# A change to a kernel

A Trainium2 kernel in Tile for eight cores. Each change is traced through the code before it is run; then its result is given, and at the end why.

## The inputs

From the reference program:

~~~python
kernel_name = 'mk_hybrid_d1_jaxref_r8_64bb93'
~~~

The reference program's inputs, by name, type and shape, before any split over the cores:

~~~text
L0_attn_a_x: bfloat16 [8, 512, 128]
L0_attn_a_Wq: bfloat16 [128, 128]
L0_attn_a_Wk: bfloat16 [128, 128]
L0_attn_a_Wv: bfloat16 [128, 128]
L0_attn_a_Wb: bfloat16 [16, 128]
L0_attn_a_Wo: bfloat16 [128, 128]
L0_attn_a_conv_q: bfloat16 [128, 4]
L0_attn_a_conv_k: bfloat16 [128, 4]
L0_attn_a_conv_v: bfloat16 [128, 4]
L0_attn_a_o_norm_w: bfloat16 [8]
L0_attn_b_Wq: bfloat16 [128, 128]
L0_attn_b_Wk: bfloat16 [128, 128]
L0_attn_b_Wv: bfloat16 [128, 128]
L0_attn_b_Wo: bfloat16 [128, 128]
L0_attn_b_bo: bfloat16 [128]
L0_ffn_Wg: bfloat16 [128, 8]
L0_ffn_W1: bfloat16 [8, 128, 256]
L0_ffn_W2: bfloat16 [8, 256, 128]
~~~

## The kernel

This version passes the check below.

~~~python
import heapq
import numpy as np
import ml_dtypes
from concourse import mybir
BF = mybir.dt.bfloat16
F32 = mybir.dt.float32
ACT = mybir.ActivationFunctionType
ALU = mybir.AluOpType
def input_shard_spec():
    return {"L0_attn_a_x": (("core_a", "core_b", "hbm"), None, None)}
def _const_tables():
    p = np.arange(128)
    i32 = np.arange(32)
    first = {"ident": np.eye(128)}
    cols = {}
    e16 = np.zeros((128, 128))
    e16[:16] = (np.arange(16)[:, None] == p[None, :] // 8)
    first["e16"] = e16
    cols["blk"] = (p[:, None] // 8 == p[None, :] // 8) * 1.0
    h4 = ((p // 8) % 4)[:, None] == np.arange(4)[None, :]
    cols["mask512"] = np.repeat(h4 * 1.0, 128, axis=1)
    cols["strict_b"] = -1.0 * (i32[None, :] > (p[:, None] % 32))
    low = 1.0 * (i32[None, :] >= (p[:, None] % 32))
    cols["low_x"] = np.concatenate([low * (p[:, None] // 32 == g) for g in range(4)], axis=1)
    cols["nmaskx"] = -cols["blk"]
    cols["maskh"] = ((p // 8) % 4)[:, None] == (np.arange(32) // 8)[None, :]
    cols["blkm"] = cols["blk"] / 8.0
    cols["mask8"] = (p[:, None] // 8 == np.arange(16)[None, :]) * 1.0
    cols["caus"] = 1.0 * (p[None, :] >= p[:, None])
    out = []
    for t in (first, cols):
        off, n = {}, 0
        for k, v in t.items():
            off[k] = (n, v.shape[1])
            n += v.shape[1]
        out.append((np.concatenate(list(t.values()), axis=1).astype(ml_dtypes.bfloat16), off))
    return out
LAZY = []
class Buf:
    def __init__(self, shape, dt, name, space="S", tile=None, avail=0.0, long=False, tag=None, bufs=1, shared=False):
        self.shape, self.dt, self.name, self.space, self.tile, self.avail, self.long = shape, dt, name, space, tile, avail, long
        self.rd, self.wr, self.last = [], [], None
        self.tag, self.bufs, self.shared = tag, bufs, shared
        if space == "S" and tile is None and tag is None:
            LAZY.append(self)
    def __getitem__(self, idx):
        return View(self, ())[idx]
class View:
    def __init__(self, buf, chain, box=None):
        self.buf, self.chain, self.box = buf, chain, box
    def _add(self, item, box=None):
        return View(self.buf, self.chain + (item,), box or self.box)
    def __getitem__(self, idx):
        box = None
        if self.box is None:
            t = idx if isinstance(idx, tuple) else (idx,)
            box = []
            for d, n in enumerate(self.buf.shape):
                if d < len(t):
                    i = t[d]
                    box.append((i, i + 1) if isinstance(i, int) else i.indices(n)[:2])
                else:
                    box.append((0, n))
        return self._add(("i", idx), box)
    def __getattr__(self, name):
        if name.startswith("_"):
            raise AttributeError(name)
        def call(*a, **k):
            return self._add(("c", name, a, k))
        return call
    def real(self):
        v = self.buf.tile
        for it in self.chain:
            v = v[it[1]] if it[0] == "i" else getattr(v, it[1])(*it[2], **it[3])
        return v
def _real(x):
    return x.real() if isinstance(x, View) else x
class Op:
    __slots__ = ("alts", "pre", "succ", "npre", "prio", "bias", "bufs", "slots", "end", "eng", "start", "pe_cost", "idx", "ready", "n", "end0", "tagged", "outn", "cols", "locks")
class Rec:
    def __init__(self, nc):
        self.nc, self.ops, self.group, self.bias = nc, [], None, 0.0
    def add(self, alts, outs, ins, slots=0, cost=0.0):
        if self.group is not None and self.group.alts:
            op = self.group
            old = op.alts[0]
            op.alts = [(old[0], old[1] + [alts[0][1]], old[2] + alts[0][2])]
            op.slots += slots
        else:
            op = self.group if self.group is not None else Op()
            op.alts = [(e, [f], c) for e, f, c in alts]
            op.tagged, op.locks = set(), set()
            op.pre, op.succ, op.bufs, op.slots, op.bias = {}, [], set(), slots, self.bias
            op.idx = len(self.ops)
            op.cols = 0.0
            self.ops.append(op)
        for v, w in [(v, False) for v in ins] + [(v, True) for v in outs]:
            b = v.buf
            box = v.box
            if b.space == "P" and b.tile is None:
                op.bufs.add(b)
            if b.tag is not None:
                op.tagged.add(b)
            if b.shared:
                op.locks.add(b)
            pe = alts[0][0] == "PE"
            whole = b.space == "P" and not b.shared
            last = b.last
            if last is not None and last[1] is op and last[2] == w and last[0] == box:
                continue
            b.last = (box, op, w)
            for obox, o in b.wr:
                if o is not op and ((whole and pe != (o.alts[0][0] == "PE")) or all(s < e2 and s2 < e for (s, e), (s2, e2) in zip(box, obox))):
                    op.pre[o] = 0 if w and not op.pre.get(o, 0) else 1
            if w:
                for obox, o in b.rd:
                    if o is not op and ((whole and pe != (o.alts[0][0] == "PE")) or all(s < e2 and s2 < e for (s, e), (s2, e2) in zip(box, obox))):
                        op.pre.setdefault(o, 0)
                b.wr.append((box, op))
            else:
                b.rd.append((box, op))
        return op
    def grp(self):
        rec = self
        class G:
            def __enter__(s):
                rec.group = Op()
                rec.group.alts = None
            def __exit__(s, *a):
                rec.group = None
        return G()
PE_NS = 0.5
WEIGH = {"DVE": 2.0, "ACT": 0.3}
def order(ops, nbanks, fetch=True):
    raw_lat = {
        ("PE", "PE"): 0.0, ("PE", "ACT"): 197.0, ("PE", "DVE"): 197.0, ("PE", "Pool"): 197.0, ("PE", "SP"): 197.0,
        ("ACT", "ACT"): 145.0, ("ACT", "DVE"): 152.0, ("ACT", "PE"): 188.0, ("ACT", "Pool"): 170.0, ("ACT", "SP"): 150.0,
        ("DVE", "DVE"): 127.0, ("DVE", "ACT"): 128.0, ("DVE", "PE"): 165.0, ("DVE", "Pool"): 157.0, ("DVE", "SP"): 150.0,
        ("Pool", "Pool"): 98.0, ("Pool", "DVE"): 75.0, ("Pool", "ACT"): 75.0, ("Pool", "PE"): 110.0, ("Pool", "SP"): 110.0,
    }
    def lat(a, b, raw):
        if a == b and not raw:
            return 0.0
        return raw_lat[a, b]
    for op in ops:
        op.succ = []
        op.npre = len(op.pre)
        op.ready = {}
        op.end = None
    for op in ops:
        for o in op.pre:
            o.succ.append(op)
    for op in reversed(ops):
        c = min(a[2] for a in op.alts)
        if op.slots:
            c = max(c, op.slots * 14.25)
        best = 0.0
        e = op.alts[0][0]
        for s in op.succ:
            best = max(best, s.n + lat(e, s.alts[0][0], s.pre[op]))
        op.n = best + c
    for op in ops:
        op.prio = op.n + op.bias
    engines = ["PE", "ACT", "DVE", "Pool", "SP"]
    free = {e: 0.0 for e in engines}
    ready = {e: [] for e in engines}
    bank_free = [0.0] * nbanks
    held = {}
    bank_of = {}
    left = {}
    for op in ops:
        for b in op.bufs:
            left[b] = left.get(b, 0) + 1
    seq = []
    slot_pos, block_start = 62, [-1e9, -3650.0]
    def push(op):
        for a in op.alts:
            ready[a[0]].append(op)
    for op in ops:
        if op.npre == 0:
            push(op)
    cache = {}
    ndone = 0
    total = len(ops)
    while ndone < total:
        best = None
        nfree = sorted(bank_free)
        for e in engines:
            cand = None
            for op in ready[e]:
                key = (op.idx, e)
                t0 = cache.get(key)
                if t0 is None:
                    t0 = 0.0
                    for o, raw in op.pre.items():
                        t0 = max(t0, o.end + lat(o.eng, e, raw))
                    t0 = max(t0, op.end0)
                    cache[key] = t0
                t = max(t0, free[e])
                for b in op.locks:
                    o = held.get((b, e != "PE"))
                    if o is not None:
                        t = max(t, o.end + raw_lat[o.eng, e])
                need = [b for b in op.bufs if b not in bank_of]
                if need:
                    k = len(need) + (2 if any(b.long for b in need) else 0)
                    t = max(t, nfree[k - 1] + 150.0)
                if t > 1e11:
                    continue
                if cand is None:
                    cand = [(t, op)]
                else:
                    cand.append((t, op))
            if not cand:
                continue
            tm = min(c[0] for c in cand)
            lim = max(tm, free[e]) + 1.0
            t, op = max((c for c in cand if c[0] <= lim), key=lambda c: c[1].prio)
            if best is None or t < best[0]:
                best = (t, op, e)
        if best is None:
            raise RuntimeError("no unit can start")
        t, op, e = best
        cost = [a for a in op.alts if a[0] == e][0][2]
        if len(op.alts) > 1:
            ch = []
            for a in op.alts:
                t2 = max(cache.get((op.idx, a[0]), t), free[a[0]], t)
                ch.append((t2 + a[2] * (1.0 + WEIGH.get(a[0], 0.0)), t2, a[0], a[2]))
            _, t, e, cost = min(ch, key=lambda c: c[0])
        for b in op.bufs:
            if b not in bank_of:
                i = min(range(nbanks), key=lambda i: bank_free[i])
                bank_of[b] = i
                bank_free[i] = 1e12
        if e == "PE" and op.slots and fetch:
            s = op.slots
            per = cost / s
            cur = t
            while s > 0:
                room = 256 - slot_pos % 256
                k = min(s, room)
                cur += k * per
                s -= k
                slot_pos += k
                if slot_pos % 256 == 0:
                    cur = max(cur, block_start[-1] + 3650.0)
                    block_start.append(cur)
            end = cur
        else:
            end = t + cost
        op.start, op.end, op.eng = t, end, e
        for b in op.locks:
            o = held.get((b, e == "PE"))
            if o is None or o.end < end:
                held[b, e == "PE"] = op
        free[e] = end
        for b in op.bufs:
            left[b] -= 1
            if left[b] == 0:
                bank_free[bank_of[b]] = end
        for a in op.alts:
            ready[a[0]].remove(op)
        seq.append((t, len(seq), op, e, [(b, bank_of[b]) for b in op.bufs]))
        ndone += 1
        for s_ in op.succ:
            s_.npre -= 1
            if s_.npre == 0:
                push(s_)
    seq.sort(key=lambda r: (r[0], r[1]))
    return seq, max(r[2].end for r in seq)
def kernel(tc, ins, outs):
    nc = tc.nc
    out = outs[0]
    P = "L0_attn_a_"
    (tab1, off1), (tab2, off2) = _const_tables()
    ctab1 = nc.inline_tensor(tab1, name="ctab1")
    ctab2 = nc.inline_tensor(tab2, name="ctab2")
    NB = 5
    KEEP_WARM = 36000.0
    R = Rec(nc)
    LAZY.clear()
    with (
        tc.sbuf_pool(name="cst", bufs=1) as cp,
        tc.psum_pool(name="ps", bufs=1) as ps1,
    ):
        nc.scalar.preload_act_table_set("silu_and_others")
        def load(shape, name, src, eng, avail, dt=BF, view=None):
            t = cp.tile(shape, dt, name=name)
            eng.dma_start(out=t[:] if view is None else view(t), in_=src)
            return Buf(shape, dt, name, tile=t, avail=avail)
        def load_x(t, avail):
            return load([128, 128], f"x_in{t}", ins[P + "x"][0, 128 * t:128 * t + 128, :], nc.sync, avail)
        x_in = [load_x(0, 2300), load_x(1, 2600), None, None]
        ct1 = load([128, tab1.shape[1]], "ct1", ctab1[:, :], nc.scalar, 2850)
        wn, cwb = {}, {}
        for i, (k, cv) in enumerate([("Wk", "conv_k"), ("Wq", "conv_q"), ("Wv", "conv_v")]):
            wn[k] = load([128, 128], "n_" + k, ins[P + k][:, :], nc.sync, 3200 + 700 * i)
            cwb[k] = load([128, 128, 4], "cwb_" + k, ins[P + cv][:, :].rearrange("o j -> (o j)").partition_broadcast(128), nc.scalar, 3700 + 700 * i,
                          view=lambda t: t[:].rearrange("p o j -> p (o j)"))
        wb = load([16, 128], "wb", ins[P + "Wb"][:, :], nc.sync, 5200)
        ct2 = load([128, tab2.shape[1]], "ct2", ctab2[:, :], nc.sync, 6700)
        for t in (2, 3):
            x_in[t] = load_x(t, 7000)
        def C(k):
            if k in off1:
                o, n = off1[k]
                return ct1[:, o:o + n]
            o, n = off2[k]
            return ct2[:, o:o + n]
        ident = C("ident")
        wlist = [("aWo", P + "Wo"), ("bWq", "L0_attn_b_Wq"), ("bWk", "L0_attn_b_Wk"), ("bWv", "L0_attn_b_Wv"), ("bWo", "L0_attn_b_Wo")]
        for k, src in wlist:
            wn[k] = load([128, 128], "n_" + k, ins[src][:, :], nc.sync, 8500)
        onw = load([128, 1], "onw", ins[P + "o_norm_w"][:].unsqueeze(0).to_broadcast([16, 8]).unsqueeze(2), nc.sync, 9300)
        wg = load([128, 8], "wg", ins["L0_ffn_Wg"][:, :], nc.sync, 9300)
        bo = load([1, 128], "bo", ins["L0_attn_b_bo"][:].unsqueeze(0), nc.sync, 9300)
        w1 = load([128, 8, 128, 2], "w1", ins["L0_ffn_W1"].rearrange("e d f -> d e f"), nc.sync, 11500,
                  view=lambda t: t[:].rearrange("d e p c -> d e (p c)"))
        w2 = load([128, 8, 2, 128], "w2", ins["L0_ffn_W2"].rearrange("e (p c) d -> p e c d", c=2), nc.sync, 13000)
        eng_of = {"PE": nc.tensor, "ACT": nc.scalar, "DVE": nc.vector, "Pool": nc.gpsimd}
        def views(xs):
            return [x for x in xs if isinstance(x, View)]
        def emit_of(e, m, a, k):
            def go():
                getattr(eng_of[e], m)(*[_real(x) for x in a], **{n: _real(x) for n, x in k.items()})
            return go
        def rec(alts, n_out=1, extra_w=(), extra_r=(), slots=0, cols=0.0):
            e, m, a, k, c = alts[0]
            outs_ = views(a[:n_out]) + views([k.get("accum_out")]) + list(extra_w)
            ins_ = views(a[n_out:]) + views([v for n, v in k.items() if n != "accum_out"]) + list(extra_r)
            op = R.add([(e, emit_of(e, m, a, k), c) for e, m, a, k, c in alts], outs_, ins_, slots=slots)
            av = max([v.buf.avail for v in ins_] + [0.0])
            op.cols += cols
            op.outn = outs_[0].buf.name if outs_ else None
            avail_of[op.idx] = max(avail_of.get(op.idx, 0.0), av)
            return op
        avail_of = {}
        def sb(shape, dt, name, tag=None, bufs=1):
            cnt[0] += 1
            return Buf(shape, dt, f"{name}_{cnt[0]}", tag=tag, bufs=bufs)
        cnt = [0]
        def bank(dt=F32, long=False):
            cnt[0] += 1
            return Buf([128, 512], dt, f"bk{cnt[0]}", space="P", long=long)
        def dve(m, n, *a, rate=1.04, base=67.0, **k):
            return rec([("DVE", m, a, k, base + rate * n)])
        def multi(engines, m, n, *a, rate=1.04, **k):
            alts = []
            for e in engines:
                if e == "DVE":
                    alts.append((e, m, a, k, 67.0 + rate * n))
                else:
                    alts.append((e, m, a, k, 110.0 + (3.0 if m == "tensor_scalar" else 2.16) * n))
            return rec(alts)
        def act(m, n, *a, psum=True, **k):
            return rec([("ACT", m, a, k, (51.0 if psum else 93.0) + n * 0.84)])
        def pool(m, n, *a, rate=2.16, base=110.0, **k):
            return rec([("Pool", m, a, k, base + rate * n)])
        def mm(o, l, r, n, conc=1, **k):
            return rec([("PE", "matmul", (o, l, r), k, max(27.0, n * PE_NS) if conc == 1 else max(7.0, n * PE_NS / conc))], slots=2, cols=n / conc)
        def tr(o, i):
            return rec([("PE", "transpose", (o, i, ident), {}, max(58.0, 128 * PE_NS))], slots=2)
        def copy(n, o, i, psum=True, engines=("ACT",)):
            alts = []
            for e in engines:
                if e == "ACT":
                    alts.append(("ACT", "copy", (o, i), {}, (51.0 if psum else 93.0) + n * 0.84))
                elif e == "DVE":
                    alts.append(("DVE", "tensor_copy", (o, i), {}, 67.0 + n * (1.04 if psum else 0.3)))
                else:
                    alts.append(("Pool", "tensor_copy", (o, i), {}, 110.0 + n * 1.0))
            return rec(alts)
        eps5 = Buf([128, 1], F32, "eps5", tile=cp.tile([128, 1], F32, name="eps5"))
        nc.gpsimd.memset(eps5.tile[:], 1e-5)
        epsn = Buf([128, 1], F32, "epsn", tile=cp.tile([128, 1], F32, name="epsn"))
        nc.gpsimd.memset(epsn.tile[:], 1e-18)
        epso = Buf([128, 1], F32, "epso", tile=cp.tile([128, 1], F32, name="epso"))
        nc.gpsimd.memset(epso.tile[:], 8e-6)
        nhalf = Buf([128, 4], F32, "nhalf", tile=cp.tile([128, 4], F32, name="nhalf"))
        nc.gpsimd.memset(nhalf.tile[:], -0.5)
        def held(name):
            t_ = ps1.tile([128, 512], F32, name=name)
            nc.vector.memset(t_[:, 0:256], 0.0)
            return Buf([128, 512], F32, name, space="P", tile=t_, shared=True)
        accb = held("acc")
        s_ps, kv_ps = accb[:, 0:32], accb[:, 64:208]
        resb = [held(f"res{i}") for i in range(2)]
        res = [resb[t % 2][:, 128 * (t // 2):128 * (t // 2) + 128] for t in range(4)]
        ones = Buf([1, 128], BF, "ones", tile=cp.tile([1, 128], BF, name="ones"))
        nc.gpsimd.memset(ones.tile[:], 1.0)
        xnT = Buf([128, 515], BF, "xnT", tile=cp.tile([128, 515], BF, name="xnT"))
        nc.gpsimd.memset(xnT.tile[:, 0:3], 0.0)
        vps = []
        for t in range(4):
            vps.append(Buf([128, 16, 9], BF, f"vp{t}", tile=cp.tile([128, 16, 9], BF, name=f"vp{t}")))
            nc.gpsimd.memset(vps[t].tile[:], 1.0)
        junk = Buf([128, 512], BF, "junk", tile=cp.tile([128, 512], BF, name="junk"))
        nc.gpsimd.memset(junk.tile[:].bitcast(F32), 0.0)
        def add_res(t, l, r, n=128):
            mm(res[t], l, r, n, start=False, stop=True, skip_group_check=True)
        table = Buf([1], F32, "acttable", tile=0)
        def bc(ap, shape):
            return ap.to_broadcast(shape)
        def c32(ap):
            return ap.rearrange("p (c i) -> p c i", i=32)
        u8 = lambda ap: ap.rearrange("p (u d) -> p u d", d=8)
        G = [slice(32 * g, 32 * g + 32) for g in range(4)]
        def tanh(o, i, n):
            rec([("ACT", "activation", (o, i, ACT.Tanh), dict(scale=0.5), 51 + n * 0.84)], extra_r=[table[0:1]])
        def table_set(name):
            rec([("ACT", "preload_act_table_set", (name,), {}, 1290.0)], extra_w=[table[0:1]])
        def lnexp(o, i, fn, n, psum=True, **k):
            rec([("ACT", "activation", (o, i, fn), k, (51 if psum else 93) + (90 if "bias" in k else 0) + n * 0.84)], extra_r=[table[0:1]])
        def stats(x, mv):
            st_ = sb([128, 6], F32, "st")
            dve("bn_stats", 128, st_[:], x)
            dve("bn_aggr", 6, mv, st_[:])
        def norm_T(x, mv, rs, dst, engines=("DVE",)):
            xn = sb([128, 128], BF, "xn")
            multi(engines, "tensor_scalar", 128, xn[:], x, mv[:, 0:1], rs, rate=1.04, op0=ALU.subtract, op1=ALU.mult)
            tp = bank(BF)
            tr(tp[:, 0:128], xn[:])
            copy(128, dst, tp[:, 0:128], engines=("ACT", "DVE"))
        def ln1(t):
            mv = sb([128, 2], F32, "mv1")
            stats(x_in[t][:], mv[:])
            ve = sb([128, 1], F32, "ve")
            dve("tensor_scalar", 1, ve[:], mv[:, 1:2], 1e-5, None, op0=ALU.add)
            rs = sb([128, 1], F32, "rs1")
            rec([("Pool", "tensor_tensor", (rs[:], ve[:], nhalf[:, 0:1]), dict(op=ALU.pow), 390.0)])
            norm_T(x_in[t][:], mv, rs[:], xnT[:, 3 + 128 * t:131 + 128 * t], ("DVE", "Pool"))
        wc = {}
        def conv_weights(k):
            pw = bank(BF)
            tr(pw[:, 0:128], wn[k][:])
            wc[k] = sb([128, 4, 128], BF, "c_" + k)
            dve("tensor_tensor", 512, wc[k][:], bc(pw[:, 0:128].unsqueeze(1), [128, 4, 128]), cwb[k][:].rearrange("p o j -> p j o"), op=ALU.mult)
        wbe = sb([128, 128], BF, "wbe")
        kq = [sb([128, 4, 2, 32], BF, "kq") for t in range(4)]
        kh = [sb([128, 128], BF, "kh") for t in range(4)]
        vb = [sb([128, 128], BF, "vb") for t in range(4)]
        kqm = [sb([128, 4, 4, 64], BF, "kqm") for t in range(4)]
        kt = [sb([128, 3, 128], BF, "kt") for t in range(4)]
        sil = [sb([128, 3, 128], BF, "sil") for t in range(4)]
        beta = [sb([128, 128], BF, "beta") for t in range(4)]
        def project(t):
            z = bank()
            for i, k in enumerate(("Wk", "Wq", "Wv")):
                with R.grp():
                    for j in range(4):
                        mm(z[:, 128 * i:128 * i + 128], wc[k][:, j, :], xnT[:, 128 * t + j:128 * t + j + 128], 128, start=(j == 0), stop=(j == 3), skip_group_check=True)
            mm(z[:, 384:512], wbe[:], xnT[:, 3 + 128 * t:131 + 128 * t], 128, start=True, stop=True, skip_group_check=True)
            rec([("ACT", "activation", (sil[t][:].rearrange("p a b -> p (a b)"), z[:, 0:384], ACT.Silu), {}, 372.0)], extra_r=[table[0:1]])
            th = sb([128, 128], BF, "th")
            tanh(th[:], z[:, 384:512], 128)
            dve("tensor_scalar", 128, beta[t][:], th[:], 0.5, 0.5, rate=0.26, op0=ALU.mult, op1=ALU.add)
        def norm_tile(t):
            sq = sb([128, 2, 128], BF, "sq")
            dve("tensor_tensor", 256, sq[:], sil[t][:, 0:2, :], sil[t][:, 0:2, :], rate=0.52, op=ALU.mult)
            ss = bank()
            mm(ss[:, 0:256], C("blk"), sq[:].rearrange("p a b -> p (a b)"), 256, start=True, stop=True)
            lg = sb([128, 256], F32, "lg")
            lnexp(lg[:], ss[:, 0:256], ACT.Ln, 256, bias=epsn[:])
            rn = sb([128, 2, 128], F32, "rn")
            lnexp(rn[:].rearrange("p a b -> p (a b)"), lg[:], ACT.Exp, 256, psum=False, scale=-0.5)
            dve("scalar_tensor_tensor", 128, kh[t][:], rn[:, 0, :], 1e6, sil[t][:, 0, :], op0=ALU.min, op1=ALU.mult)
            dve("scalar_tensor_tensor", 128, kq[t][:, :, 1, :], c32(rn[:, 1, :]), 1e6, c32(sil[t][:, 1, :]), op0=ALU.min, op1=ALU.mult)
            dve("tensor_tensor", 128, kq[t][:, :, 0, :], c32(kh[t][:]), c32(beta[t][:]), rate=0.52, op=ALU.mult)
            multi(("DVE", "Pool") if t > 1 else ("DVE",), "tensor_tensor", 1024, kqm[t][:], bc(kq[t][:].rearrange("p c k i -> p c (k i)").unsqueeze(2), [128, 4, 4, 64]),
                  bc(C("mask512").rearrange("p (h b) -> p h b", b=128)[:, :, 0:64].unsqueeze(1), [128, 4, 4, 64]), rate=0.52, op=ALU.mult)
            dve("tensor_tensor", 128, vb[t][:], sil[t][:, 2, :], beta[t][:], rate=0.52, op=ALU.mult)
            dve("transpose", 128, kt[t][:, 0, :], kq[t][:, :, 0, :])
            dve("transpose", 128, kt[t][:, 1, :], vb[t][:])
            dve("transpose", 128, kt[t][:, 2, :], kh[t][:])
        class D:
            pass
        def warm():
            wb_ = bank()
            for i in range(11):
                mm(wb_[:], junk[:, 0:128], junk[:], 512, start=True, stop=True)
            sink = sb([128, 8], F32, "sink")
            copy(8, sink[:], wb_[:, 0:8], engines=("ACT",))
        st = [D() for _ in range(4)]
        def delta_tile(t):
            q, b = t // 2, t % 2
            d = st[t]
            tt = slice(b * 128, (b + 1) * 128)
            B = sb([128, 16, 32], BF, "B", f"B{t}", 2)
            A = sb([128, 16, 48], BF, "AX", f"AX{t}", 2)
            qk = sb([128, 16, 32], BF, "qk")
            d.qk = sb([128, 16, 4, 32], BF, "qkx")
            pool("tensor_copy", 128, A[:, :, 32:40], u8(kt[t][:, 0, :]), rate=1.0)
            pool("tensor_copy", 128, A[:, :, 40:48], u8(kt[t][:, 1, :]), rate=1.0)
            for i in range(2):
                g1 = bank()
                with R.grp():
                    for c in (2 * i, 2 * i + 1):
                        for g in range(4):
                            mm(g1[G[g], (c % 2) * 256:(c % 2) * 256 + 256], kh[t][G[g], c * 32:c * 32 + 32],
                               kqm[t][G[g], c, :, :].rearrange("p h i -> p (h i)"), 256, conc=4, start=True, stop=True)
                v = g1[:].rearrange("p (u k i) -> p u k i", k=2, i=32)
                r = slice(8 * i, 8 * i + 8)
                if t < 2:
                    dve("tensor_tensor", 256, B[:, r, :], v[:, :, 0, :], bc(C("strict_b").unsqueeze(1), [128, 8, 32]), op=ALU.mult)
                else:
                    act("copy", 256, B[:, r, :], v[:, :, 0, :])
                    pool("tensor_tensor", 256, B[:, r, :], B[:, r, :], bc(C("strict_b").unsqueeze(1), [128, 8, 32]), op=ALU.mult)
                act("copy", 256, qk[:, r, :], v[:, :, 1, :])
                dve("transpose", 256, A[:, r, 0:32], B[:, r, :])
                multi(("Pool",), "tensor_tensor", 1024, d.qk[:, r], bc(qk[:, r, :].unsqueeze(2), [128, 8, 4, 32]),
                      bc(C("low_x").rearrange("p (g i) -> p g i", i=32).unsqueeze(1), [128, 8, 4, 32]), rate=0.52, op=ALU.mult)
            for lev in range(4):
                An = sb([128, 16, 48], BF, "AX", f"AX{t}", 2)
                Bn = sb([128, 16, 32], BF, "B", f"B{t}", 2)
                for i in range(2):
                    p = bank()
                    r = slice(i * 8, i * 8 + 8)
                    v = p[:, 0:384].rearrange("p (u k) -> p u k", k=48)
                    for h in range(2):
                        with R.grp():
                            for u in range(4 * h, 4 * h + 4):
                                for g in range(4):
                                    mm(p[G[g], u * 48:u * 48 + 48], B[G[g], 8 * i + u, :], A[G[g], 8 * i + u, :], 48, conc=4, start=True, stop=True)
                    copy(256, An[:, r, 0:32], v[:, :, 0:32])
                    dve("tensor_tensor", 128, An[:, r, 32:48], v[:, :, 32:48], A[:, r, 32:48], op=ALU.add)
                    dve("transpose", 256, Bn[:, r, :], An[:, r, 0:32])
                A, B = An, Bn
            wu = sb([128, 2, 4, 32], BF, "wu")
            p = bank()
            for h in range(4):
                with R.grp():
                    for u in range(4 * h, 4 * h + 4):
                        for g in range(4):
                            mm(p[G[g], u * 16:u * 16 + 16], B[G[g], u, :], A[G[g], u, 32:48], 16, conc=4, start=True, stop=True)
            v = p[:, 0:256].rearrange("p (c h w d) -> p c h w d", h=4, w=2, d=8)
            xv = A[:, :, 32:48].rearrange("p (c h) (w d) -> p c h w d", h=4, w=2)
            for w in range(2):
                dve("tensor_tensor", 128, wu[:, w].rearrange("p c (h d) -> p c h d", h=4), v[:, :, :, w, :], xv[:, :, :, w, :], op=ALU.add)
            pp = bank()
            with R.grp():
                for c in range(4):
                    cc = slice(c * 32, c * 32 + 32)
                    for g in range(4):
                        mm(pp[G[g], 256 + 64 * c:320 + 64 * c], kt[t][G[g], 2, cc], wu[G[g], :, c, :], 64, conc=4, start=True, stop=True)
            with R.grp():
                for u in range(16):
                    mm(pp[:, 0:256].rearrange("p (w u d) -> p w u d", w=2, d=8)[:, :, u, :], d.qk[:, u].rearrange("p g i -> p (g i)"),
                       wu[:, :, u // 4, 8 * (u % 4):8 * (u % 4) + 8], 16, start=True, stop=True)
            pws = sb([128, 4, 2, 32], BF, "pws")
            act("copy", 256, pws[:].rearrange("p c w k -> p (c w k)"), pp[:, 256:512])
            pts = sb([128, 4, 32], BF, "pts")
            dve("transpose", 128, pts[:], pws[:, :, 0, :])
            d.pt = sb([128, 4, 4, 32], BF, "pt")
            multi(("DVE", "Pool"), "tensor_tensor", 512, d.pt[:], bc(pts[:].unsqueeze(2), [128, 4, 4, 32]), bc(C("nmaskx").rearrange("p (g k) -> p g k", k=32).unsqueeze(1), [128, 4, 4, 32]), rate=0.52, op=ALU.mult)
            d.rb = sb([128, 4, 32], BF, "rb")
            multi(("DVE", "Pool"), "tensor_tensor", 128, d.rb[:], pws[:, :, 1, :], bc(C("maskh").unsqueeze(1), [128, 4, 32]), rate=0.52, op=ALU.mult)
            d.ot = sb([128, 256], F32, "ot")
            dve("transpose", 256, d.ot[:], pp[:, 0:256])
            d.qt = sb([128, 4, 32], BF, "qt")
            multi(("DVE", "Pool"), "tensor_tensor", 128, d.qt[:], kq[t][:, :, 1, :], c32(d.ot[:, 0:128]), op=ALU.subtract)
        s_sb = [None]
        sbd = [None]
        def scan_tile(t):
            q, b = t // 2, t % 2
            d = st[t]
            po = bank(long=True)
            for c in range(4):
                cc = 4 * t + c
                if cc > 0:
                    mm(po[:, c * 32:c * 32 + 32], sbd[0][:].rearrange("p h d -> p (h d)"), d.qt[:, c, :], 32, start=True, stop=True)
                if cc < 15:
                    with R.grp():
                        mm(s_ps, ident, d.rb[:, c, :], 32, start=False, stop=True, skip_group_check=True)
                        if cc > 0:
                            mm(s_ps, d.pt[:, c, :, :].rearrange("p g k -> p (g k)"), s_sb[0][:], 32, start=False, stop=True, skip_group_check=True)
                    s_sb[0] = sb([128, 32], BF, "s_sb")
                    copy(32, s_sb[0][:], s_ps, engines=("DVE",))
                    sbd[0] = sb([128, 4, 32], BF, "sbd")
                    pool("tensor_tensor", 128, sbd[0][:], bc(s_sb[0][:].unsqueeze(1), [128, 4, 32]), C("blk").rearrange("p (g k) -> p g k", k=32), op=ALU.mult)
            o = d.ot
            o0 = 160 if t == 0 else 128
            dve("tensor_tensor", 128, o[:, o0:256], o[:, o0:256], po[:, o0 - 128:128], op=ALU.add)
            osq = sb([128, 128], BF, "osq")
            multi(("DVE", "Pool"), "tensor_tensor", 128, osq[:], o[:, 128:256], o[:, 128:256], op=ALU.mult)
            pm = bank()
            mm(pm[:, 0:128], C("blkm"), osq[:], 128, start=True, stop=True)
            lg = sb([128, 128], F32, "olg")
            lnexp(lg[:], pm[:, 0:128], ACT.Ln, 128, bias=epso[:])
            rn = sb([128, 128], F32, "orn")
            lnexp(rn[:], lg[:], ACT.Exp, 128, psum=False, scale=-0.5)
            onp = sb([128, 128], BF, "onp")
            multi(("DVE", "Pool"), "tensor_tensor", 128, onp[:], o[:, 128:256], rn[:], op=ALU.mult)
            add_res(t, onp[:], wt["aWo"][:])
        wt = {}
        def weights_T(ks):
            onws = sb([128, 1], F32, "onws")
            for k in ks:
                pw = bank(BF)
                tr(pw[:, 0:128], wn[k][:])
                wt[k] = sb([128, 128], BF, "t_" + k)
                if k == "aWo":
                    dve("tensor_scalar", 1, onws[:], onw[:], 1.0, None, op0=ALU.mult)
                    act("activation", 128, wt[k][:], pw[:, 0:128], ACT.Copy, scale=onws[:])
                else:
                    act("copy", 128, wt[k][:], pw[:, 0:128])
        def ln_T(x):
            mv = sb([128, 2], F32, "mv")
            stats(x, mv[:])
            lg = sb([128, 1], F32, "lnl")
            lnexp(lg[:], mv[:, 1:2], ACT.Ln, 1, psum=False, bias=eps5[:])
            rs = sb([128, 1], F32, "lnr")
            lnexp(rs[:], lg[:], ACT.Exp, 1, psum=False, scale=-0.5)
            xt = sb([128, 128], BF, "xt")
            norm_T(x, mv, rs[:], xt[:])
            return xt
        def ffn_tile(t):
            xt = ln_T(res[t])
            pl = bank()
            mm(pl[:, 0:8], xt[:], wg[:], 27, start=True, stop=True)
            m8 = sb([128, 8], F32, "m8")
            dve("max", 8, m8[:], pl[:, 0:8])
            nm = sb([128, 1], F32, "nm")
            dve("tensor_scalar", 1, nm[:], m8[:, 0:1], -1.0, None, op0=ALU.mult)
            ex = sb([128, 8], F32, "ex")
            lnexp(ex[:], pl[:, 0:8], ACT.Exp, 8, bias=nm[:])
            em = sb([128, 8], F32, "em")
            den = sb([128, 1], F32, "den")
            dve("scalar_tensor_tensor", 8, em[:], pl[:, 0:8], m8[:, 1:2], ex[:], base=130.0, op0=ALU.is_ge, op1=ALU.mult, accum_out=den[:])
            rd = sb([128, 1], F32, "rd")
            dve("reciprocal", 2, rd[:], den[:])
            cb = sb([128, 8], BF, "cb")
            dve("tensor_scalar", 8, cb[:], em[:], rd[:], None, base=130.0, op0=ALU.mult)
            for i in range(2):
                pc = bank()
                with R.grp():
                    for e in range(4):
                        mm(pc[:, e * 128:e * 128 + 128], bc(cb[:, 4 * i + e:4 * i + e + 1], [128, 128]), ident, 128, start=True, stop=True)
                xs = sb([128, 4, 128], BF, "xs", f"xs{t}", 2)
                if i == 0 or t == 3:
                    dve("tensor_tensor", 512, xs[:], pc[:].rearrange("p (e t) -> p e t", t=128), bc(xt[:].unsqueeze(1), [128, 4, 128]), op=ALU.mult)
                else:
                    act("copy", 512, xs[:].rearrange("p e t -> p (e t)"), pc[:])
                    pool("tensor_tensor", 512, xs[:], xs[:], bc(xt[:].unsqueeze(1), [128, 4, 128]), op=ALU.mult)
                for k in range(2):
                    ph = bank()
                    h = sb([128, 2, 2, 128], BF, "h", f"h{t}", 4)
                    with R.grp():
                        for e in range(2):
                            for f in range(2):
                                o = (e * 2 + f) * 128
                                mm(ph[:, o:o + 128], w1[:, 4 * i + 2 * k + e, :, f], xs[:, 2 * k + e, :], 128, start=True, stop=True)
                    hv = h[:].rearrange("p a b c -> p (a b c)")
                    rec([("ACT", "activation", (hv, ph[:], ACT.Relu), {}, 478.0),
                         ("DVE", "tensor_scalar", (hv, ph[:], 0.0, None), dict(op0=ALU.max), 600.0)])
                    with R.grp():
                        for e in range(2):
                            ee = 4 * i + 2 * k + e
                            for f in range(2):
                                add_res(t, h[:, e, f, :], w2[:, ee, f, :])
        kvs = [None]
        def la_tile(t):
            xt = ln_T(res[t])
            ont = sb([128, 128], BF, "ont")
            xb_ = xt[:]
            pq = bank()
            with R.grp():
                mm(pq[:, 0:128], wt["bWq"][:], xb_, 128, start=True, stop=True)
                mm(pq[:, 128:256], wt["bWk"][:], xb_, 128, start=True, stop=True)
                mm(pq[:, 256:384], xb_, wt["bWk"][:], 128, start=True, stop=True)
                mm(pq[:, 384:512], xb_, wt["bWv"][:], 128, start=True, stop=True)
            ex = sb([128, 384], BF, "lex")
            lnexp(ex[:], pq[:, 0:384], ACT.Exp, 384)
            ex1 = sb([128, 384], BF, "lex1")
            dve("tensor_scalar", 384, ex1[:], ex[:], 1.0, None, rate=0.26, op0=ALU.min)
            phi = sb([128, 384], BF, "phi")
            dve("scalar_tensor_tensor", 384, phi[:], pq[:, 0:384], 0.0, ex1[:], op0=ALU.max, op1=ALU.add)
            vp = vps[t]
            act("copy", 128, vp[:, :, 0:8], pq[:, 384:512].rearrange("p (h d) -> p h d", d=8))
            qm = sb([128, 4, 128], BF, "qm")
            dve("tensor_tensor", 512, qm[:], bc(phi[:, 0:128].unsqueeze(1), [128, 4, 128]), C("mask512").rearrange("p (a b) -> p a b", b=128), rate=0.52, op=ALU.mult)
            pts = []
            for g in range(4):
                pg = bank()
                mm(pg[:], phi[G[g], 128:256], qm[G[g], :, :].rearrange("p a b -> p (a b)"), 512, conc=4, start=True, stop=True)
                pt = sb([128, 4, 128], BF, "lpt")
                if g == 0 or (t == 3 and g == 2):
                    dve("tensor_tensor", 512, pt[:], pg[:].rearrange("p (a b) -> p a b", b=128), bc(C("caus").unsqueeze(1), [128, 4, 128]), op=ALU.mult)
                else:
                    act("copy", 512, pt[:].rearrange("p a b -> p (a b)"), pg[:])
                    rec([("Pool", "affine_select", (pt[:], pt[:]), dict(pattern=[[0, 4], [1, 128]], base=0, channel_multiplier=-1, compare_op=ALU.is_ge, fill=0.0), 580.0)])
                pts.append(pt)
            po = bank(long=True)
            if t > 0:
                mm(po[:, 0:144], phi[:, 0:128], kvs[0][:].rearrange("p h d -> p (h d)"), 144, start=True, stop=False, skip_group_check=True)
            for g in range(4):
                with R.grp():
                    for h in range(4 * g, 4 * g + 4):
                        mm(po[:, 9 * h:9 * h + 9], pts[h // 4][:, h % 4, :], vp[:, h, :], 27, start=(t == 0), stop=True, skip_group_check=True)
            if t < 3:
                mm(kv_ps, phi[:, 256:384], vp[:].rearrange("p h d -> p (h d)"), 144, start=False, stop=True, skip_group_check=True)
                kvs[0] = sb([128, 16, 9], BF, "kvs")
                dve("tensor_tensor", 144, kvs[0][:], kv_ps.rearrange("p (h d) -> p h d", d=9), bc(C("mask8").unsqueeze(2), [128, 16, 9]), op=ALU.mult)
            ov = po[:, 0:144].rearrange("p (h d) -> p h d", d=9)
            dn = sb([128, 16], F32, "dn")
            dve("tensor_scalar", 16, dn[:], ov[:, :, 8], 1e-5, None, op0=ALU.add)
            rc = sb([128, 16], F32, "rc")
            dve("reciprocal", 16, rc[:], dn[:], base=150)
            on = sb([128, 16, 8], BF, "lon")
            dve("tensor_tensor", 128, on[:], ov[:, :, 0:8], bc(rc[:].unsqueeze(2), [128, 16, 8]), op=ALU.mult)
            tp = bank(BF)
            tr(tp[:, 0:128], on[:].rearrange("p h d -> p (h d)"))
            act("copy", 128, ont[:], tp[:, 0:128])
            add_res(t, ones[:], bo[:])
            add_res(t, ont[:], wt["bWo"][:])
        mine = [Buf([128, 128], BF, f"mine{t}", tile=cp.tile([128, 128], BF, name=f"mine{t}")) for t in range(4)]
        every = [cp.tile([128, 8, 128], BF, name=f"every{t}") for t in range(4)]
        def send(t):
            def go():
                with tc.collective(replica_groups=[list(range(8))], shared_outs=[every[t][:]], sems=1) as cc:
                    (recv,) = cc.sems
                    cc.remote_dma_broadcast_einops(every[t][:], mine[t].tile[:], remote_sem=recv, repeat="R p f -> S p R f")
                    cc.wait_inc(recv, 16, acquire=[every[t][:]])
                nc.sync.dma_start(out=out[:, 128 * t:128 * t + 128, :].rearrange("r p d -> p r d"), in_=every[t][:])
            R.add([("SP", go, 5000.0)], [], [mine[t][:]])
        BIAS = [13500.0, 9000.0, 4500.0, 0.0]
        def at(t):
            R.bias = BIAS[t]
        at(0)
        warm()
        ln1(0)
        conv_weights("Wk")
        conv_weights("Wq")
        conv_weights("Wv")
        pw = bank()
        mm(pw[:, 0:128], wb[:], ct1[0:16, off1["e16"][0]:off1["e16"][0] + 128], 128, start=True, stop=True)
        act("copy", 128, wbe[:], pw[:, 0:128])
        project(0)
        at(1)
        ln1(1)
        project(1)
        at(0)
        table_set("natural_log_exp_and_others")
        norm_tile(0)
        at(1)
        norm_tile(1)
        at(2)
        table_set("silu_and_others")
        for t in (2, 3):
            at(t)
            ln1(t)
            project(t)
        at(2)
        table_set("natural_log_exp_and_others")
        norm_tile(2)
        at(3)
        norm_tile(3)
        weights_T(["aWo", "bWq", "bWk", "bWv", "bWo"])
        for t in range(4):
            at(t)
            add_res(t, ident, x_in[t][:])
            delta_tile(t)
            scan_tile(t)
            ffn_tile(t)
            la_tile(t)
            ffn_tile(t)
            copy(128, mine[t][:], res[t], engines=("DVE", "ACT"))
            send(t)
        for op in R.ops:
            op.end0 = avail_of.get(op.idx, 0.0)
        seq, length = order(R.ops, NB)
        print("predicted", length, "units", len(R.ops))
        EngT = mybir.EngineType
        def place(v_buf, i):
            if v_buf.tile is None:
                v_buf.tile = ps1.tile([128, 512], v_buf.dt, name=v_buf.name, tag=f"b{i}")
        for b in LAZY:
            b.tile = cp.tile(b.shape, b.dt, name=b.name)
        fill = []
        if KEEP_WARM:
            pe = sorted((op.start, op.end, op.cols) for _, _, op, e, _ in seq if e == "PE")
            t_end = pe[-1][1]
            w0, W = KEEP_WARM, 1700.0
            while w0 < t_end:
                w1_ = w0 + W
                have = sum(c * max(0.0, min(e_, w1_) - max(s_, w0)) / max(e_ - s_, 1.0) for s_, e_, c in pe)
                n = int(np.ceil(max(0.0, 1.12 * W - have) / 304.0))
                for i in range(n):
                    fill.append(w0 + (i + 0.5) * W / n)
                w0 = w1_
        def filler(b):
            nc.tensor.matmul(b.tile[:, 0:304], junk.tile[:, 0:128], junk.tile[:, 0:304], start=True, stop=True, skip_group_check=True)
        placed = set()
        with tc.manual_schedule(engines={EngT.PE, EngT.Activation, EngT.DVE, EngT.Pool}):
            for t, _, op, e, banks in seq:
                for b, i in banks:
                    place(b, i)
                for b in sorted(op.tagged, key=lambda b: b.name):
                    if b.tile is None:
                        b.tile = cp.tile(b.shape, b.dt, name=b.name, tag=b.tag, bufs=b.bufs)
                fresh = [b for b, i in banks if b.name not in placed and b.dt == F32]
                placed.update(b.name for b, i in banks)
                while fill and fill[0] <= t and e == "PE" and fresh:
                    fill.pop(0)
                    filler(fresh[0])
                for f in [a for a in op.alts if a[0] == e][0][1]:
                    f()
~~~

## The check

Each version is built for the chip and then run in the instruction-level simulator with its race detector on. The run must end, and the outputs must be finite and agree with the reference within bounds. A version can fail by a data race, a semaphore race, a deadlock, NaN or inf, wrong values, a read of memory that it has not written, or a refusal by the build. The simulator fills memory that was never written with NaN and refuses most reads of bytes that still belong to an earlier tile. Tile gives a tile its slot at its first write; tiles of one tag take their slots in the order in which the code first writes them, while other ready work may be reordered; a deadlock over slots is found when the kernel is built. The race detector takes semaphore waits and drains, with what follows from them, as order. Queue order serves between TensorE's matmuls and transposes, except in the row-tile case below; on another engine it does not order a compute instruction's write after an earlier compute instruction's read, whatever the distance. It also counts as data races, when nothing orders them, two engines on one PSUM bank and 32-partition quadrant, reads included; two matmuls from different row tiles of one tiling mode into one bank and quadrant; and two Pool instructions in which different Q7 cores both read or both write the same 16 partitions, the cores being counted from each operand's start partition. A wait on an engine's compute instruction covers its earlier compute instructions. Most reads of SBUF or PSUM bytes last written under another tensor's name are refused, padding included.

## Change 1, to the kernel above

~~~diff
--- before.py
+++ after.py
@@ -118,6 +118,10 @@
                         op.pre.setdefault(o, 0)
                 b.wr.append((box, op))
             else:
+                if whole:
+                    for obox, o in b.rd:
+                        if o is not op:
+                            op.pre.setdefault(o, 0)
                 b.rd.append((box, op))
         return op
     def grp(self):
@@ -130,7 +134,7 @@
                 rec.group = None
         return G()
 PE_NS = 0.5
-WEIGH = {"DVE": 2.0, "ACT": 0.3}
+WEIGH = {"DVE": 1.0, "ACT": 0.3}
 def order(ops, nbanks, fetch=True):
     raw_lat = {
         ("PE", "PE"): 0.0, ("PE", "ACT"): 197.0, ("PE", "DVE"): 197.0, ("PE", "Pool"): 197.0, ("PE", "SP"): 197.0,
@@ -198,9 +202,9 @@
                     cache[key] = t0
                 t = max(t0, free[e])
                 for b in op.locks:
-                    o = held.get((b, e != "PE"))
-                    if o is not None:
-                        t = max(t, o.end + raw_lat[o.eng, e])
+                    for e2, o in held.get(b, {}).items():
+                        if e2 != e:
+                            t = max(t, o.end + raw_lat[e2, e])
                 need = [b for b in op.bufs if b not in bank_of]
                 if need:
                     k = len(need) + (2 if any(b.long for b in need) else 0)
@@ -251,9 +255,7 @@
             end = t + cost
         op.start, op.end, op.eng = t, end, e
         for b in op.locks:
-            o = held.get((b, e == "PE"))
-            if o is None or o.end < end:
-                held[b, e == "PE"] = op
+            held.setdefault(b, {})[e] = op
         free[e] = end
         for b in op.bufs:
             left[b] -= 1
@@ -723,7 +725,7 @@
                     cc.wait_inc(recv, 16, acquire=[every[t][:]])
                 nc.sync.dma_start(out=out[:, 128 * t:128 * t + 128, :].rearrange("r p d -> p r d"), in_=every[t][:])
             R.add([("SP", go, 5000.0)], [], [mine[t][:]])
-        BIAS = [13500.0, 9000.0, 4500.0, 0.0]
+        BIAS = [13500,9000,4500,0]
         def at(t):
             R.bias = BIAS[t]
         at(0)
~~~

### Trace

1. The hunks in order.
 - `Rec.add`: a read of a non-shared PSUM `Buf` now gets an edge from every earlier reader of that `Buf`.
 - `WEIGH["DVE"]` goes from 2.0 to 1.0. It touches ops with several engine choices.
 - `order`, start time: the lock on the shared banks (`acc`, `res0`, `res1`) looks at the last op of every other engine, not only of the other side of PE against non-PE.
 - `order`, bookkeeping: `held` becomes a dict per buffer keyed by engine.
 - `BIAS` becomes integers of equal value.
 No shape, tag, pool, bank count, semaphore or operand is rewritten.

2. New reader edges: can they close a cycle? `for obox, o in b.rd: if o is not op: op.pre.setdefault(o, 0)` points only at ops recorded earlier. A group is one op, its members are recorded with nothing between, and all groups hold PE matmuls. PE never reads PSUM here, so a group never reads a `whole` buffer. Every edge runs from lower `idx` to higher, so "no unit can start" cannot come from this. `setdefault` keeps an existing 1, so a RAW edge is not weakened.

3. Are the latency keys there? Readers of non-shared PSUM are ACT and DVE. `lat` on equal engines with raw 0 returns 0.0. (ACT, DVE) and (DVE, ACT) are in `raw_lat`, as are the pairs with PE. No KeyError.

4. Example of the new edges: `g1` in `delta_tile(0)`. Readers are DVE (B), ACT (qk). Before, both could be planned at the same time on one bank, and the emitted program depended on the generated waits. Now ACT is planned after DVE ends plus 128. For `pq` in `la_tile` the chain is the Exp read on ACT, the phi read on DVE, then the vp copy on ACT. The planned order agrees with the recorded order. The Trainium skill's PSUM page says two engines on one bank and quadrant collide, reads included, and the order between engines is supplied from the emitted program by Tile's bank tracking. The plan chooses the sequence.

5. Is the emitted sequence still a legal one? `seq.sort(key=lambda r: (r[0], r[1]))` sorts by start. Each successor starts at or after `o.end`, and every cost is above zero, so a producer's start is strictly smaller. With alternatives, `t2 = max(cache.get(...), free[a[0]], t)` can only grow from `t`, and `t` already includes `o.end`. Data order holds whichever engine is chosen.

6. Bank reuse: can a new tile of tag `b{i}` be written before an old reader is emitted? `bank_free[bank_of[b]] = end` takes the end of the last op handled, not the largest end. Two unordered readers could have made that too early. With the new edges the last reader starts after all others end. Example: `pp` is read by `pws` on ACT, then by the `d.ot` transpose on DVE, now in this order. The next tile starts at that end plus 150. This hunk narrows the hazard.

7. Number of banks: NB = 5 plus `acc`, `res0`, `res1` is 8 tiles of 2 KiB per partition, which is the 16 KiB of PSUM. `need` and `long` are unchanged. Reader edges lengthen the holding of a bank, but a holder's remaining readers need no new bank, since a PSUM op names one such buffer at a time. No starvation cycle arises here.

8. Locks on shared banks: `for e2, o in held.get(b, {}).items(): if e2 != e`. First trip: the dict is empty, no delay. Middle: DVE copies `s_ps`, so `held[accb]["DVE"]` is set; a PE matmul then starts at its end plus 165. Last: the `mine` copy on ACT after DVE `bn_stats` on `resb` gets plus 128. Keys used are among PE, ACT and DVE, since Pool and SP never take `accb` or `resb`. Ends on one engine rise, so replacing without comparison keeps the latest. `held` inside `order` is local and does not clash with `held(name)` in `kernel`.

9. Could switching engine after the lock was computed break something? The `mine` copy may be picked as DVE, then moved to ACT without the DVE lock. Its planned start may then come less than 128 after the end of a DVE access of the other half of `resb`. This is a planning slip only: the emitted instructions are on `ps1` tiles, where same-bank pairs of two engines are given waits.

10. WEIGH: which operands may move? `d.pt`, `d.rb`, `d.qt`, `osq`, `onp`, `kqm`, `xn` choose DVE or Pool; all inputs are SBUF tiles (`pws`, `pts`, `kq`, `ot`, `sil`-derived, `x_in`). `norm_T(res...)` allows DVE only. Thus Pool never meets PSUM. `copy(128, dst, tp)` and Relu choose ACT or DVE, both able to read PSUM and write SBUF. All start at partition 0, so the quadrant rule on two SBUF inputs is not touched, and Pool cores split identically.

11. Numbers: Relu on DVE and on ACT gives the same bf16. Changed order of adds in `res` is limited by box overlap edges with raw 1, so the chain keeps recorded order. `start=False` on `acc` and `res` follows a zero memset, safe with either bit state. `la_tile` `po`: the 144-column `start=True` matmul overlaps each later box, so it stays first. `project` groups remain atomic.

12. Tagged SBUF slots: `AX{t}` and `B{t}` have 2 slots and `order` does not model them. Could A2 of level 1 be written before level 0's half i=1 has read A0? The halves are independent until `wu`, so the edges permit it. If emitted so, ACT's copy into A2 waits on A0's DVE add, while a DVE transpose of A2 may stand ahead of that add: a deadlock. What resists it is priority: the lagging half has the larger `op.n`, and both halves use the same engines. The likeliest gap is t >= 2, where B's i=1 mask on Pool can stand behind a 2322 ns `d.qk` op. i=0 needs about 2300 ns to reach the A2 write. Lower DVE weight takes work off Pool, which tends to shorten this lag. The full schedule is not computable by hand, so this stays possible, not shown.

13. `xs{t}` (2) and `h{t}` (4): one `ffn_tile` writes two `xs` and four `h`, and the second call follows through `res[t]`. `res[t]` is read by `bn_stats` only after all adds that read the earlier `h`, so reuse is ordered.

14. Filler: it writes a fresh fp32 bank only ahead of that bank's first PE op, and the real matmuls start with `start=True`. A moved schedule changes counts, not this rule. `BIAS` integers add to floats.

15. Weighing: the edits change the plan and leave operands alone; the PSUM edits make it stricter. The riskiest effect is the reshuffled order against the two-slot `AX` and `B` tags, held by longest-path priority, not by an edge. A pass is forecast, with a deadlock as the remaining risk.

Verdict before the run: it passes the check (chance of passing: 80 in 100).

### Result

The version deadlocked.

~~~text
concourse.bass_interp.DeadlockException: Deadlock detected!
Tile AX_494_2401 (needed by I-2402, InstTensorCopy from kernel.py::328) is waiting for a slot of tag 'AX3' of pool 'cst' (bufs=2); all of that tag's slots are held by AX_486_2132, AX_490_2266.
If the tiles on a line above must be live at the same time, raise bufs= for their tag or give some of them another tag.
Core 0, ins I-2411, InstActivation from kernel.py::328 deadlocked waiting for instruction I-2402, InstTensorCopy from kernel.py::328 to start in instruction I-2411
Core 0, ins I-2413, InstTensorScalarPtr from kernel.py::328 deadlocked waiting for instruction I-2411, InstActivation from kernel.py::328 to complete in instruction I-2413
Core 0, ins I-2430, InstTensorCopy from kernels/tile
~~~

## Trying a fix

Step 12 found this fault: in `delta_tile(3)`, `AX_494_2401` needs a third slot of `AX3`, held by `AX_486_2132` and `AX_490_2266`. Tag `B3` shares the gap. An edge must order the halves before a bank is taken; five slots each would strain SBUF.

~~~diff
--- before.py
+++ after.py
@@ -360,6 +360,6 @@
         def pool(m, n, *a, rate=2.16, base=110.0, **k):
             return rec([("Pool", m, a, k, base + rate * n)])
-        def mm(o, l, r, n, conc=1, **k):
-            return rec([("PE", "matmul", (o, l, r), k, max(27.0, n * PE_NS) if conc == 1 else max(7.0, n * PE_NS / conc))], slots=2, cols=n / conc)
+        def mm(o, l, r, n, conc=1, extra_r=(), **k):
+            return rec([("PE", "matmul", (o, l, r), k, max(27.0, n * PE_NS) if conc == 1 else max(7.0, n * PE_NS / conc))], extra_r=extra_r, slots=2, cols=n / conc)
         def tr(o, i):
             return rec([("PE", "transpose", (o, i, ident), {}, max(58.0, 128 * PE_NS))], slots=2)
@@ -524,5 +524,5 @@
                             for u in range(4 * h, 4 * h + 4):
                                 for g in range(4):
-                                    mm(p[G[g], u * 48:u * 48 + 48], B[G[g], 8 * i + u, :], A[G[g], 8 * i + u, :], 48, conc=4, start=True, stop=True)
+                                    mm(p[G[g], u * 48:u * 48 + 48], B[G[g], 8 * i + u, :], A[G[g], 8 * i + u, :], 48, conc=4, extra_r=[A[:, :, 32:48]], start=True, stop=True)
                     copy(256, An[:, r, 0:32], v[:, :, 0:32])
                     dve("tensor_tensor", 128, An[:, r, 32:48], v[:, :, 32:48], A[:, r, 32:48], op=ALU.add)
~~~

Each level's matmuls now follow both `DVE` adds that wrote `A[:, :, 32:48]`, so both halves have finished with the preceding `A` and `B` before a third tile is written. The edges run backwards in record order and hold no bank while waiting, and SBUF use is unchanged. The plan moves again, which could expose another ordering fault; `xs` and `h` remain ordered through `res[t]`, so a pass is likely. Chance of passing: 86 in 100.

The patched version passed the check.

The patched version passes, so the added reads remove the reported deadlock; it was not run on a chip. They cure the fault but give up overlap: a half's matmuls wait for the other half's add of the preceding level. "must order the halves before a bank is taken" is too strong: an edge at the first write would also order them. "Each level's matmuls" is false for level 0, whose `A` columns 32:48 Pool copies wrote. `B3` was not tested alone.

## Why change 1 failed

The deciding rule is Tile's: a tile's first write needs a free slot, and a slot is released only after the old tile's last access. In a manual schedule none of those accesses may therefore wait, through data or through its engine's order, for that first write. `Rec.add` makes edges only within one `Buf`, and `order` has no model of tag slots. `bufs=2` also stands in the passing original, where only its particular schedule protected these lines.

On a chip. The build stops while the instructions are being ordered, so no program exists and nothing reaches a chip.

The trace in hindsight. Step 12 found the mechanism, though not the level: the names 486, 490 and 494 are four apart, as the `An` tiles of successive levels are, while the first `A` and level 0's `An` are five apart. So `AX_486` is not the first `A`, and the refused write belongs to level 2 or 3, not level 1. The step then discounted the mechanism, and step 15 repeats the reason: "What resists it is priority". In `order`, priority only chooses among candidates with `c[0] <= lim`, and a lagging half that is not ready is no candidate. Sharing engines gives no protection either.

The step took less Pool work as relief, without asking what extra work on DVE could do to the adds that release `AX`.

Steps 4 and 6 tested the reader edges on `g1`, `pq` and `pp`, not on `p` in the level loop. There the edge makes the add that reads `v[:, :, 32:48]` start no earlier than 152 after the ACT copy of the same half ends. That can delay a reader of the old `A` in the plan. The patched version keeps the reader edges, the locks and `WEIGH`, and passes with the levels ordered; no run tested any one of those hunks alone, so which one set off the fault is not shown.

Step 11 misstates a detail: a matmul writing `res` gets raw 0 from the earlier write, not 1; the order still holds.

To carry over. When a change alters costs, edges or locks of a hand-written scheduler feeding a manual schedule, check each rotating tag for an order, by a direct edge or a chain of them, from the last readers of the old tile to the first write of the tile that takes its slot. Priority among ready operations does not supply that order.
